# A change to a kernel

A Trainium2 kernel in raw Bass. Each change is traced through the code before it is run; then its result is given, and at the end why.

## The inputs

From the reference program:

~~~python
kernel_name = 'mk_macaron_d2_jaxref_r8_d2c130'
~~~

The reference program's inputs, by name, type and shape:

~~~text
L0_attn_x: float32 [8, 512, 128]
L0_attn_W_in: float32 [400, 128]
L0_attn_conv_w: float32 [384, 4]
L0_attn_conv_b: float32 [384]
L0_attn_A_param: float32 [16]
L0_attn_dt_bias: float32 [16]
L0_attn_W_out: float32 [128, 128]
L0_ffn_w_gate: float32 [8, 128]
L0_ffn_W1: float32 [8, 128, 512]
L0_ffn_b1: float32 [8, 512]
L0_ffn_W2: float32 [8, 512, 128]
L0_ffn_b2: float32 [8, 128]
L1_attn_W_q: float32 [128, 128]
L1_attn_W_k: float32 [128, 128]
L1_attn_W_v: float32 [128, 128]
L1_ffn_wqkv: float32 [2, 128, 1536]
L1_ffn_q_scale: float32 [2, 64]
L1_ffn_k_scale: float32 [2, 64]
L1_ffn_wo: float32 [2, 512, 128]
L1_ffn_ln_g: float32 [2, 128]
L1_ffn_ln_b: float32 [2, 128]
L1_ffn_w1: float32 [2, 128, 682]
L1_ffn_b1: float32 [2, 682]
L1_ffn_w2: float32 [2, 341, 128]
L1_ffn_b2: float32 [2, 128]
~~~

## The kernel

This version passes the check below. Parts that the changes do not touch are left out, as marked.

~~~python
import math
from contextlib import ExitStack
import numpy as np
import concourse.bass as bass
from concourse import mybir
F32 = mybir.dt.float32
F32R = mybir.dt.float32r
BF16 = mybir.dt.bfloat16
ALU = mybir.AluOpType
ACT = mybir.ActivationFunctionType
AX = mybir.AxisListType
P = 128
NB = 8
T = 512
TT = T // P
NE = 8
HC = 4
# ... lines 18 to 20 left out
WIN = 64
NW = T // WIN
HP = 4
NHD = 8
DH = 64
HID = 341
MC = 3
MW = 114
LN_EPS = 1e-5
MASKED = -1e30
TOP = 2
HALVES = 2
NH_SEQ = NB // HALVES
# ... lines 34 to 38 left out
RING = 4
REGION = CAP + P
ROWS = NE * REGION + P
# ... lines 42 to 50 left out
START = 1
# ... lines 52 to 56 left out
    def sem(self, name):
        self.sems.append(self.nc.alloc_semaphore(name=name))
        return self.sems[-1]
# ... lines 60 to 77 left out
    for raw, hi, lo in pairs:
# ... lines 79 to 84 left out
def store_phase(nc, m, out):
    with Phase(nc) as c:
        xout = c.enter_context(nc.sbuf_tensor("out_tokens", [P, NB * TT, P], F32))
        turned = c.sem("out_turned")
        ready = c.sem("out_ready")
# ... lines 90 to 93 left out
        def _(pe):
            for b in range(NB):
                if b >= 2:
                    pe.wait_ge(ready, b - 1)
                for t in range(TT):
                    col = b * T + t * P
                    tr = pe.transpose(m.ps[:, b % 2, t * P:(t + 1) * P], m.x[:, col:col + P], m.ident[:])
# ... lines 101 to 113 left out
class Norm:
    def __init__(self, nc, c, m, name, cb, vb, shift=False, switch=False, own=True):
# ... lines 116 to 118 left out
        self.sq, self.rstd, self.out = sb("sq"), sb("rstd"), sb("xn")
        sem = lambda n: c.sem(f"{name}_{n}")
        self.taken, self.centred, self.squared = sem("taken"), sem("centred"), sem("squared")
        self.varied, self.logged, self.scaled, self.normed = sem("varied"), sem("logged"), sem("scaled"), sem("normed")
        self.zeroed = sem("zeroed")
    def start(self, eng):
        if self.shift:
            eng.memset(self.xs[P // 2:, 0:1], 0.0).then_inc(self.zeroed, 1)
            eng.wait_ge(self.zeroed, START + 1)
    def take(self, eng, n, src, b, after=None):
# ... lines 129 to 134 left out
    def centre(self, pe, n, src=None):
        if src is None:
            pe.wait_ge(self.taken, START + (n + 1) * (1 + self.shift))
        pe.wait_ge(self.normed, START + n)
        pe.matmul(self.m.ps[:, self.cb, :], self.m.center[:], self.xs[:] if src is None else src, start=True,
                  stop=True).then_inc(self.centred, 1)
    def square(self, act, n):
        act.wait_ge(self.centred, START + n + 1)
        act.wait_ge(self.varied, START + n)
        act.activation(self.sq[:], self.m.ps[:, self.cb, :], ACT.Square).then_inc(self.squared, 1)
    def variance(self, pe, n):
        pe.wait_ge(self.squared, START + n + 1)
        pe.wait_ge(self.logged, START + n)
        pe.matmul(self.m.ps[:, self.vb, :], self.m.mean_of[:], self.sq[:], start=True, stop=True).then_inc(self.varied, 1)
    def scale(self, act, n):
# ... lines 150 to 152 left out
        act.wait_ge(self.normed, START + n)
        act.activation(self.rstd[:], self.m.ps[:, self.vb, :], ACT.Ln, bias=self.m.eps[:, 0:1]).then_inc(self.logged, 1)
        act.wait_ge(self.logged, START + n + 1)
        act.activation(self.rstd[:], self.rstd[:], ACT.Exp, scale=-0.5).then_inc(self.scaled, 1)
    def norm(self, dve, n, out=None):
        dve.wait_ge(self.scaled, START + n + 1)
        dve.tensor_tensor(self.out[:] if out is None else out, self.m.ps[:, self.cb, :], self.rstd[:],
                          ALU.mult).then_inc(self.normed, 1)
def held(nc, engine, table, lo, n, top):
    return nc.values_load_multi_w_load_instructions(
        table[0:1, bass.ds(lo, n)], engines=(engine,), min_val=0, max_val=top,
# ... lines 164 to 181 stand in the diff
        sb = lambda n, s, d=F32: c.enter_context(nc.sbuf_tensor(f"{name}_{n}", s, d))
        sem = lambda n: c.sem(f"{name}_{n}")
        xs = sb("xs", [P, RING, GROUP, WIDE])
# ... lines 185 to 193 left out
        scattered = [c.zero_sem(f"{name}_scattered{h}") for h in range(HALVES)]
# ... lines 195 to 198 left out
        sums, nmean, spread = sb("sums", [P, NB * TT]), sb("nmean", [P, NB * TT]), sb("spread", [P, NB * TT])
        spread_log, rstd = sums, sb("rstd", [P, NB * TT])
        squares = [t[:, i, :, :] for t in (xh, xl) for i in range(2)]
        gap, weight = sb("gap", [P, NB * TT, NE]), sb("weight", [P, NB * TT, NE])
        peak, second, marked_at = sb("peak", [P, MOST]), sb("second", [P, MOST]), sb("marked_at", [P, MOST])
        vote, rest = sb("vote", [P, MOST, NE]), sb("rest", [P, MOST, NE])
        picked = sb("picked", [P, TOP, NB * TT, NE])
        chosen, before = sb("chosen", [P, PAD + MOST, NE], BF16), sb("before", [P, 2, PAD + MOST, NE], BF16)
# ... lines 207 to 209 left out
        total, rtotal, pos = sb("total", [P, NB * TT]), spread, sb("pos", [P, MOST, NE])
        base = sb("base", [P, HALVES, NE])
        one_row = lambda n, s: sb(n, [1, HALVES] + s)
# ... lines 213 to 215 left out
        over = spent[:].rearrange("o h s e -> o (h s e)")[:, :HALVES * NE * CAP // P].rearrange("o (h e s) -> o h e s", h=HALVES, e=NE)
        past = m.x[0:1, NB * T:NB * T + HALVES * LATE * NE].rearrange("o (h s e) -> o h s e", h=HALVES, e=NE)
        owner, skipped, row = one_row("owner", [LATE]), one_row("skipped", [LATE]), one_row("row", [LATE])
        tails = sb("tails", [1, NE], mybir.dt.int32)
        turned, kept, scored, meaned, squared, logged, deviated = (
# ... lines 221 to 227 stand in the diff
            tokens = bench[:].rearrange("p (s d) -> p s d", d=P)
            raw1 = [route.xt[:, k, NH_SEQ:, :, :].rearrange("q n t d -> q (n t d)")[:, :NE // 2 * T].rearrange("q (e t) -> q e t", t=T)
                    for k in range(TOP)]
# ... lines 231 to 237 left out
            primed, blanked, gate_done, gate_kept, hi_done, lo_done = (
                sem(n) for n in ("primed", "blanked", "gate_done", "gate_kept", "hi_done", "lo_done"))
        block = c.block()
        parts = [slice(e, e + PART) for e in range(0, NE, PART)]
        half_of = lambda t, e: t[e.start // (NE // 2)][:, e.start % (NE // 2):e.start % (NE // 2) + e.stop - e.start]
        raw1_of, raw2_of = lambda e: half_of(raw1, e), lambda e: half_of(raw2, e)
        by_tile = lambda lo, hi: slice(lo * TT, hi * TT)
# ... lines 245 to 287 stand in the diff
                for t in range(GROUP):
                    tr = pe.transpose(m.ps[:, XB, t * P:(t + 1) * P], xs[:, k % RING, t, :P], m.ident[:])
                tr.then_inc(x_turned, 1)
            def up(i, q, e):
# ... lines 292 to 295 left out
                flat = lambda t: t[:].rearrange("p e t -> p (e t)")[:, cols]
                k, t = q // GROUP, q % GROUP
                mm3(pe, m.ps[:, UB[q % 2], :], (xh[:, k % 2, t, :], xl[:, k % 2, t, :]),
                    (flat(w.w1h), flat(w.w1l))).then_inc(up_done, 1)
            def turn_g(i, q):
                pe.wait_ge(gelued, START + ROUND * i + q + 1)
                pe.wait_ge(gl_done, START + ROUND * i + q - 1)
                for k in range(HC):
                    tr = pe.transpose(m.ps[:, GB[q % 2], k * P:(k + 1) * P], g[:, q % 2, k, :], m.ident[:])
                tr.then_inc(g_turned, 1)
            def down(i, q, e):
                pe.wait_ge(gl_done, START + ROUND * i + q + 1)
                pe.wait_ge(y_done, START + ROUND * i + q - 1)
                bank = m.ps[:, YB[q % 2], :]
                flat = w.w2[:].rearrange("p e k s d -> p (e k s d)")
                for k in range(HC):
                    at = lambda n: flat[:, bass.ds(e * (HC * 2 * P) + k * 2 * P, n)]
                    pe.matmul(bank[:, :2 * P], gh[:, q % 2, k, :], at(2 * P), start=k == 0, stop=False)
                    mm = pe.matmul(bank[:, :P], gl[:, q % 2, k, :], at(P), start=False, stop=k == HC - 1)
                mm.then_inc(down_done, 1)
            def round_of(i, first=False, upto=ROUND):
                es = held(nc, mybir.EngineType.PE, route.owner, ROUND * i, upto + GROUP, NE - 1)
                for q in range(upto):
# ... lines 319 to 321 left out
                    if q >= 2 or not first:
                        turn_g(i, q - 2)
                    if q >= 3 or not first:
                        down(i, q - 3, es[q - 3 + GROUP])
            if first:
                pe.wait_ge(gate_in, START + 32)
                pe.matmul(m.ps[:, CB, :NE], m.center[:], w.gate[:], start=True, stop=True).then_inc(gate_done, 1)
# ... lines 329 to 353 stand in the diff
            turn_x(0, 0)
            round_of(0, first=True)
            with pe.Fori(0, NR - 1) as b:
# ... lines 357 to 365 left out
            for n in range(NB):
                pe.wait_ge(summed, START + n + 1)
                if n >= len(BACK):
                    pe.wait_ge(x_done, START + n - len(BACK) + 1)
                for t in range(TT):
                    tr = pe.transpose(m.ps[:, BACK[n % 2], t * P:(t + 1) * P], acc[:, n % 2, t, :], m.ident[:])
                tr.then_inc(back, 1)
        @block.scalar
        def _(act):
            def keep(b):
# ... lines 376 to 382 stand in the diff
                    at = b * TT + t
                    sq = act.activation(squares[b % NH_SEQ][:, t, :], source(b)[:, t, :], ACT.Square, bias=nmean[:, at:at + 1],
# ... lines 385 to 397 stand in the diff
                act.activation(route.xt[:, 1, b, :, :P], route.xt[:, 0, b, :, :P], ACT.Copy).then_inc(doubled, 1)
            def weight_uppers():
                for i, e in enumerate(parts):
                    act.wait_ge(w1_in[i], START + 16)
                    act.activation(w.w1h[:, e, :], raw1_of(e), ACT.Copy).then_inc(hi_done, 1)
                    act.wait_ge(w2_in[i], START + 16 * PART)
                    act.activation(w.w2[:, e, :, 0, :], raw2_of(e), ACT.Copy).then_inc(hi_done, 1)
            if first:
# ... lines 406 to 414 left out
            if first:
                act.wait_ge(gate_done, START + 1)
                act.activation(w.gate_c[:], m.ps[:, CB, :NE], ACT.Copy).then_inc(gate_kept, 1)
                act.wait_ge(blanked, START + 2)
# ... lines 419 to 444 stand in the diff
            def gelu(i, q):
                act.wait_ge(biased, START + ROUND * i + q + 1)
                act.wait_ge(g_turned, START + ROUND * i + q - 1)
                act.activation(g[:, q % 2, :, :].rearrange("p k d -> p (k d)"), pre[:, q % 2, :], ACT.Gelu).then_inc(gelued, 1)
            def upper(i, q):
                act.wait_ge(g_turned, START + ROUND * i + q + 1)
                act.wait_ge(down_done, START + ROUND * i + q - 1)
                act.activation(gh[:, q % 2, :, :].rearrange("p k d -> p (k d)"), m.ps[:, GB[q % 2], :],
                               ACT.Copy).then_inc(gh_done, 1)
            def round_of(i, first=False, upto=ROUND):
# ... lines 455 to 477 left out
        def _(dve):
            count = [0]
            def step(ins_, wait=True):
                ins_.then_inc(chain, 1)
                count[0] += 1
                if wait:
                    dve.wait_ge(chain, START + count[0])
            def means(b):
                at = by_tile(b, b + 1)
                if first:
                    dve.wait_ge(tok_in[b], START + 16)
                else:
                    dve.wait_ge(turned, START + b + 1)
# ... lines 491 to 509 stand in the diff
                wide = lambda t: t.unsqueeze(2).to_broadcast([P, n, NE])
                step(dve.scalar_tensor_tensor(out=v, in0=z, scalar=0.0, in1=order, op0=ALU.is_ge, op1=ALU.mult))
                step(dve.tensor_reduce(at, v, AX.X, ALU.max))
                step(dve.tensor_tensor(won[:, 0], v, wide(at), ALU.is_equal))
                step(dve.scalar_tensor_tensor(out=r, in0=won[:, 0], scalar=MASKED, in1=z, op0=ALU.mult, op1=ALU.add))
                step(dve.tensor_reduce(second[:, :n], r, AX.X, ALU.max))
                step(dve.tensor_tensor(r, r, wide(second[:, :n]), ALU.is_ge))
                step(dve.tensor_tensor(v, r, order, ALU.mult))
                step(dve.tensor_reduce(at, v, AX.X, ALU.max))
                step(dve.tensor_tensor(won[:, 1], v, wide(at), ALU.is_equal))
                if i:
                    dve.wait_ge(ranked, START + i)
                step(dve.tensor_tensor(chosen[:, PAD:PAD + n, :], won[:, 0], won[:, 1], ALU.add))
                part = chosen
                for j, s in enumerate(strides(n)):
                    part, last = before[:, j % 2, :, :], part
                    sm = dve.tensor_tensor(part[:, PAD:PAD + n, :], last[:, PAD:PAD + n, :], last[:, PAD - s:PAD - s + n, :], ALU.add)
# ... lines 527 to 532 stand in the diff
                step(dve.tensor_reduce(total[:], weight[:], AX.X, ALU.add), False)
                step(dve.tensor_tensor(given, picked[:], weight[:].unsqueeze(1).to_broadcast([P, TOP, NB * TT, NE]), ALU.mult))
                step(dve.reciprocal(rtotal[:], total[:]), False)
                step(dve.tensor_reduce(gsum[:], given, AX.X, ALU.add))
                for k in range(TOP):
                    step(dve.scalar_tensor_tensor(out=route.share[:, :, k, :], in0=gsum[:, k, :].rearrange("p (b t) -> p b t", t=TT),
# ... lines 539 to 557 stand in the diff
                for k in range(TOP):
                    ix = dve.tensor_copy(route.index[:, lo:hi, k, :], place[:, k, :n].rearrange("p (b t) -> p b t", t=TT))
                ix.then_inc(indexed, 1)
            def marks(h):
                lo, hi = h * NH_SEQ, (h + 1) * NH_SEQ
                step(dve.memset(route.xt[:, :, lo:hi, :, P:], 0.0))
                for k in range(TOP):
                    ids = m.ids[:, (k * NB + lo) * TT:(k * NB + hi) * TT].rearrange("q (n t o) -> q n t o", t=TT, o=1)
                    mk = dve.tensor_copy(route.xt[:, k, lo:hi, :, P:P + 1], ids)
                mk.then_inc(marked, 1)
            def tables():
                flat = lambda t: t[:].rearrange("o h e -> o (h e)")
# ... lines 570 to 575 left out
                dve.tensor_copy(tails[:], base[0:1, 1, :]).then_inc(tailed, 1)
# ... lines 577 to 604 left out
                dve.tensor_copy(route.owner[:, GROUP + EARLY:], owner[:, 1, :]).then_inc(tabled, 1)
            def weight_lowers():
                for i, e in enumerate(parts):
                    dve.wait_ge(hi_done, START + 2 * i + 1)
                    dve.tensor_tensor(w.w1l[:, e, :], raw1_of(e), w.w1h[:, e, :], ALU.subtract).then_inc(lo_done, 1)
                    dve.wait_ge(hi_done, START + 2 * i + 2)
                    dve.tensor_tensor(w.w2[:, e, :, 1, :], raw2_of(e), w.w2[:, e, :, 0, :], ALU.subtract).then_inc(lo_done, 1)
            if first:
                dve.memset(m.blank[:], 0.0).then_inc(blanked, 1)
                dve.memset(m.eps[:], LN_EPS)
                dve.memset(m.ones_bf[:], 1.0)
                dve.memset(m.mean_of[:], 1.0 / P).then_inc(blanked, 1)
            step(dve.memset(chosen[:, :PAD, :], 0.0), False)
            step(dve.memset(before[:, :, :PAD, :], 0.0), False)
# ... lines 619 to 626 stand in the diff
                dve.wait_ge(low_in, START + 16)
                dve.tensor_copy(m.low_bf[:], raw_low).then_inc(primed, 1)
                dve.wait_ge(primed, START + 1)
# ... lines 630 to 654 stand in the diff
                weight_lowers()
                dve.wait_ge(lo_done, START + 2 * len(parts))
# ... lines 657 to 662 stand in the diff
            def keep_x(i, k):
                dve.wait_ge(xh_done, START + RING * i + k + 1)
                dve.tensor_copy(goal[:, bass.ds(ROUND * i + GROUP * k, GROUP)], xs[:, k % RING, :, P]).then_inc(aimed, 1)
                dve.tensor_tensor(xl[:, k % 2, :, :].rearrange("p t d -> p (t d)"), m.ps[:, XB, :],
                                  xh[:, k % 2, :, :].rearrange("p t d -> p (t d)"), ALU.subtract).then_inc(split, 1)
# ... lines 668 to 671 left out
            def lower(i, q):
                dve.wait_ge(gh_done, START + ROUND * i + q + 1)
                dve.tensor_tensor(gl[:, q % 2, :, :].rearrange("p k d -> p (k d)"), m.ps[:, GB[q % 2], :],
                                  gh[:, q % 2, :, :].rearrange("p k d -> p (k d)"), ALU.subtract).then_inc(gl_done, 1)
# ... lines 676 to 705 left out
            def add(n):
                dve.wait_ge(back, START + n + 1)
                xb = m.x[:, n * T:(n + 1) * T]
                dve.tensor_tensor(xb, m.ps[:, BACK[n % 2], :], xb, ALU.add).then_inc(x_done, 1)
# ... lines 710 to 720 left out
        def _(pool):
            def send_x(n, k, t):
                pool.indirect_dma_start(
                    x_sorted[:, :], bass.IndirectOffsetOnAxis(ap=route.index[:, n, k, t:t + 1], axis=0),
                    route.xt[:, k, n, t, :], None).then_inc(scattered[n // NH_SEQ], 16)
            def send_y(q):
                pool.wait_ge(aimed, START + q // GROUP + 1)
                pool.wait_ge(y_done, START + q + 1)
# ... lines 729 to 747 stand in the diff
                if n >= NH_SEQ + 2:
# ... lines 749 to 754 stand in the diff
                pool.wait_ge(scattered[1], 16 * TOP * TT * (n - NH_SEQ + 1))
            for q in range(sent, NTILE):
                send_y(q)
        @block.sync
        def _(sp):
            def load(n, at):
                if n == EARLY // GROUP:
                    sp.wait_ge(scattered[1], 16 * TOP * TT * (NB - NH_SEQ))
# ... lines 763 to 766 left out
                for t in range(GROUP):
                    sp.dma_start(xs[:, n % RING, t, :], x_sorted[bass.ds(at[t], P), :]).then_inc(x_in[n % RING], 16)
# ... lines 769 to 777 left out
            if first:
                sp.dma_start(m.ident[:], consts["ident"]).then_inc(ident_in, 16)
                for b in range(NB):
                    sp.dma_start(tokens[:, b * TT:(b + 1) * TT, :], x_in_hbm[b].rearrange("(t p) d -> p t d", p=P)).then_inc(tok_in[b], 16)
                for i, e in enumerate(parts):
                    sp.dma_start(raw1_of(e), consts["L0_ffn_W1"][e].rearrange("e d h -> d e h")).then_inc(w1_in[i], 16)
                    for k in range(e.start, e.stop):
                        sp.dma_start(raw2_of(slice(k, k + 1))[:, 0, :, :], consts["L0_ffn_W2"][k].rearrange("(k p) d -> p k d", p=P)).then_inc(w2_in[i], 16)
                sp.dma_start(w.b2[:], consts["b2_flat"].to_broadcast([P, NE * P])).then_inc(bias_in, 16)
                sp.dma_start(w.b1[:], consts["b1_flat"].to_broadcast([P, NE * T])).then_inc(bias_in, 16)
                sp.wait_ge(blanked, START + 3)
                sp.dma_start(x_sorted[NE * REGION:, :], m.blank[:]).then_inc(spare_out, 16)
            sp.wait_ge(tailed, START + 1)
            at = held(nc, mybir.EngineType.SP, tails, 0, NE, ROWS - P)
            for e in range(NE):
                sp.dma_start(x_sorted[bass.ds(at[e], P), :], m.blank[:]).then_inc(m.tail_out, 16)
# ... lines 794 to 806 left out
    route.index, route.share = sb("index", [P, NB, TOP, TT], mybir.dt.uint32), sb("share", [P, NB, TOP, TT])
    route.owner, route.rows = sb("owner", [1, NTILE + GROUP], mybir.dt.int32), sb("rows", [1, NTILE + GROUP], mybir.dt.int32)
# ... lines 809 to 817 left out
    w.b1, w.gate, w.gate_c = sb("b1", [P, NE * T]), sb("w_gate", [P, NE]), sb("gate_c", [P, NE])
    w.b2 = sb("b2", [P, NE * P])
    return w
def ssm_phase(nc, m, ins, route):
    with Phase(nc) as c:
        sb = lambda n, s, d=F32: c.enter_context(nc.sbuf_tensor(f"ssm_{n}", s, d))
        sem = lambda n: c.sem(f"ssm_{n}")
        DTB, ZB = 2, 3
        CONV = (4, 5, 7)
        XB = [4, 5]
# ... lines 828 to 838 left out
        raw = sb("raw", [P, 3, T + 3])
# ... lines 840 to 848 left out
        ins_in, zeroed, stepped, conved = sem("ins_in"), sem("zeroed"), sem("stepped"), sem("conv_in")
        chain, absd, exped, logged, curves = sem("chain"), sem("absd"), sem("exped"), sem("logged"), sem("curves")
# ... lines 851 to 872 left out
        def _(pe):
# ... lines 874 to 896 left out
            first = lns[0]
# ... lines 898 to 977 left out
            def step(ins_):
                ins_.then_inc(chain, 1)
                count[0] += 1
                dve.wait_ge(chain, START + count[0])
# ... lines 982 to 1093 left out
    m.both_bf, m.masks = sb("both_bf", [P, P], BF16), sb("masks_bf", [P, 2, T], BF16)
# ... lines 1095 to 1105 left out
def gated_setup_phase(nc, m, ws, ins):
    WAYS, WB = 3, 0
    with Phase(nc) as c:
        sb = lambda n, s, d=F32: c.enter_context(nc.sbuf_tensor(f"last_{n}", s, d))
        sem = lambda n: c.sem(f"last_{n}")
# ... lines 1111 to 1113 left out
        scales, lnw, b1 = sb("qk_scales", [P, 2, 4, DH]), sb("ln_w", [P, 2, 2]), sb("b1_raw", [P, 2, 2 * MC])
# ... lines 1115 to 1138 left out
        def _(pool):
            def weights(l):
                w, raw, raw1 = ws[l], raws[:, l, :], raw1s[:, l, :]
# ... lines 1142 to 1155 left out
        def _(dve):
# ... lines 1157 to 1164 left out
            for k in range(2):
                for r in range(2):
                    rows = slice(r * WIN, (r + 1) * WIN)
                    dve.tensor_copy(m.both_bf[rows, k * WIN:(k + 1) * WIN], m.ident[rows, rows])
            w, raw, raw1 = ws[0], raws[:, 0, :], raw1s[:, 0, :]
# ... lines 1170 to 1187 left out
        def _(pe):
            def bias(l):
# ... lines 1190 to 1192 left out
                for i in range(2 * MC):
                    lo = (i // MC) * HID + (i % MC) * MW
                    n = min(MW, HID - (i % MC) * MW)
                    at = l * 2 * MC + i
                    mm = pe.matmul(m.ps[:n, WB, at:at + 1], raw1s[:, l, lo:lo + n], lnw[:, l, 1:2], start=True, stop=True)
# ... lines 1198 to 1213 left out
def macaron_phase(nc, m, app, ws, route):
    A, K, S, O, V, F, G = 0, 1, 2, 4, 5, 6, 7
# ... lines 1216 to 1218 left out
    H2 = 2
# ... lines 1220 to 1223 left out
    with Phase(nc) as c:
        name = f"mac{app}"
        sb = lambda n, s, d=F32: c.enter_context(nc.sbuf_tensor(f"{name}_{n}", s, d))
        sem = lambda n: c.sem(f"{name}_{n}")
# ... lines 1228 to 1231 left out
        sums, squares = (spare[:, i * T:(i + 2) * T].rearrange("q (k t) -> q k t", k=2) for i in (4, 6))
        ss, rn, rc = sb("ss", [P, 2, NHD]), sb("rn", [P, 2, NHD]), sb("rc", [P, 2, NHD])
        qkn = sb("qkn", [P, 2, 2, T])
        qt, kt = sb("qt", [P, HP, P]), sb("kt", [P, HP, WIN + T])
        v, v_even = sb("v", [P, NT, NHD, DH]), sb("v_even", [P, NT, NHD, DH])
        probs, nmax = sb("probs", [P, H2, HP, P]), sb("nmax", [P, H2, HP])
        psum, prec = sb("psum", [P, H2, HP]), sb("prec", [P, H2, HP])
        pts, ot = sb("pts", [P, H2, T]), sb("ot", [P, HP, P])
# ... lines 1240 to 1243 left out
        zeroed, blanked = sem("zeroed"), sem("blanked")
        taken, hi_done, split = sem("taken"), sem("hi_done"), sem("split")
        qk_projected, v_projected = sem("qk_projected"), sem("v_projected")
# ... lines 1247 to 1253 stand in the diff
        pv_done, ot_kept, y_done, u_done, v_kept = sem("pv_done"), sem("ot_kept"), sem("y_done"), sem("u_done"), sem("v_kept")
        v_copied = [sem(f"v_copied{t}") for t in range(NT)]
        f_taken, f_centred, f_squared, f_varied = sem("f_taken"), sem("f_centred"), sem("f_squared"), sem("f_varied")
# ... lines 1257 to 1264 left out
        def _(pe):
# ... lines 1266 to 1284 left out
            def turn_qk(k, t):
# ... lines 1286 to 1289 left out
                pe.wait_ge(normed, START + k + 1)
                for which, kept, done in ((1, kt_kept, k_turned), (0, qt_kept, q_turned)):
                    if not live(k + 1):
                        pe.wait_ge(kept, START + k)
                    for p in range(HP):
                        tr = pe.transpose(m.ps[:, A + which, p * P:(p + 1) * P], qkn[:, t % 2, which, p * P:(p + 1) * P], m.ident[:])
                    tr.then_inc(done, 1)
# ... lines 1297 to 1311 stand in the diff
                        pe.matmul(m.ps[:WIN, S + r, :], m.both_bf[rows, :WIN], m.masks[rows, 1, :], start=False, stop=True,
                                  skip_group_check=True)
                for p in range(HP):
                    for k in range(2):
                        for r in range(H2):
                            rows = slice(DH * r, DH * r + DH)
                            lo = t * P + k * WIN
                            mm = pe.matmul(m.ps[k * WIN:(k + 1) * WIN, S + r, p * P:(p + 1) * P],
                                           qt[rows, p, k * WIN:(k + 1) * WIN], kt[rows, p, lo:lo + 2 * WIN],
                                           start=False, stop=True, skip_group_check=True)
                mm.then_inc(sim_done, 1)
            def turn_probs(n, r):
# ... lines 1324 to 1326 left out
                for p in range(HP):
                    tr = pe.transpose(m.ps[:, S + r, p * P:(p + 1) * P], probs[:, r, p, :], m.ident[:])
                tr.then_inc(pt_done[r], 1)
            def values(k, j, t):
# ... lines 1331 to 1337 left out
                for p in range(HP):
                    for half in range(2):
                        for r in range(H2):
                            cols = slice(p * P + half * WIN, p * P + (half + 1) * WIN)
                            mm = pe.matmul(m.ps[r * DH:(r + 1) * DH, O, cols], (v_even, v)[half][:, t, H2 * p + r, :],
                                           pts[:, r, cols], start=True, stop=True)
                mm.then_inc(pv_done, 1)
            def output(k, j, lay):
# ... lines 1346 to 1349 left out
                for p in range(HP):
                    mm = pe.matmul(m.ps[:, O, :P], wo[:, p, :], ot[:, p, :], start=(p == 0), stop=(p == HP - 1))
                mm.then_inc(y_done, 1)
# ... lines 1353 to 1373 left out
            def down(j, lay):
# ... lines 1375 to 1380 left out
                for i in range(MC):
                    mm = pe.matmul(m.ps[:, G, :], w.w2[:width[i], i, :], prod[:width[i], i, :], start=(i == 0), stop=(i == MC - 1))
# ... lines 1383 to 1425 left out
        def _(act):
# ... lines 1427 to 1440 left out
            def keep_v(k, j, t):
# ... lines 1442 to 1444 left out
                if live(k - NT):
                    act.wait_ge(pv_done, PV_BASE + k - NT + 1)
                    last, at = (j, t - 3) if t == 3 else (j - 1, t + 1)
# ... lines 1448 to 1548 left out
            def norms(k):
                if not live(k):
                    return
                dve.wait_ge(squared, START + k + 1)
                dve.wait_ge(ss_logged, START + k)
                dve.tensor_reduce(ss[:], squares[:].rearrange("q k (h d) -> q k h d", d=DH), AX.X, ALU.add).then_inc(ss_done, 1)
# ... lines 1555 to 1793 left out
def global_phase(nc, m, ins):
    with Phase(nc) as c:
        sb = lambda n, s, d=F32: c.enter_context(nc.sbuf_tensor(f"glob_{n}", s, d))
        sem = lambda n: c.sem(f"glob_{n}")
        ln = Norm(nc, c, m, "glob_ln", 0, 1)
        raw = sb("raw", [P, 3, P])
# ... lines 1800 to 1805 left out
        squared, v_kept, ss_done, ss_logged, rn_done = sem("squared"), sem("v_kept"), sem("ss_done"), sem("ss_logged"), sem("rn_done")
        k_scaled, q_scaled, feated, x_done = sem("k_scaled"), sem("q_scaled"), sem("feated"), sem("x_done")
        block = c.block()
        Q, K, V, SS = 2, 3, 4, 5
# ... lines 1810 to 1907 left out
    k["before"] = np.tile((e[None, :] < e[:, None]).astype(np.float32), (P, 1, 1))
# ... lines 1909 to 1924 left out
    first = np.where((key >= q) & (key < WIN), MASKED, 0.0)
    k["masks"] = np.tile(np.stack([later, first], 1), (P // WIN, 1, HP)).astype(np.float32)
# ... lines 1927 to 1931 left out
    base = (half + f32(0.4 * DH)) / f32(1.4 * DH)
# ... lines 1933 to 1947 left out
        m.eps, m.before = sb("eps", [P, 1]), sb("before", [P, NE, NE])
        m.ps = c.enter_context(nc.psum_tensor("banks", [P, 8, T], F32))
        m.base0, m.steps = sb("base0", [P, HALVES, NE]), sb("steps", [P, CAP // P + LATE])
        m.low_bf, m.ones_bf = sb("low_bf", [P, P], BF16), sb("ones_bf", [P, P], BF16)
# ... lines 1952 to 1997 left out
        lo = (i // MC) * HID + (i % MC) * MW
# ... lines 1999 to 2018 left out
~~~

## The check

Each version is built for the chip and then run in the instruction-level simulator with its race detector on. The run must end, and the outputs must be finite and agree with the reference within bounds. A version can fail by a data race, a semaphore race, a deadlock, NaN or inf, wrong values, a read of memory that it has not written, or a refusal by the build. The simulator fills memory that was never written with NaN and refuses most reads of bytes that still belong to an earlier tile.

## Change 1, to the kernel above

~~~diff
--- before.py
+++ after.py
@@ -164,18 +164,16 @@
         skip_runtime_bounds_check_because="the table is made of counts that the shapes bound")[1]
 def moe_phase(nc, m, app, w, route, x_sorted, y_tokens, x_in_hbm, consts):
     XB, UB, GB, YB = 0, [1, 2], [3, 4], [5, 6]
-    TURNS, LB, PB, CB, BACK = 4, (4, 7), (5, 6), 6, (7, 0)
+    TURN, SB, CB, BACK = (0, 1, 2, 3, 5, 6), (4, 7), 6, (7, 0)
     ROUND = RING * GROUP
     NR, ODD = NTILE // ROUND, NTILE % ROUND
     ahead = lambda q, upto: q % GROUP == 1 and (upto == ROUND or q // GROUP + 1 < upto // GROUP)
     PART = 2
-    GROUPS = [(0, 1), (1, NH_SEQ), (NH_SEQ, NB)]
-    HALF = GROUPS.index((NH_SEQ, NB))
-    AT = [sum((hi - lo) * TT * NE + NE for lo, hi in GROUPS[:i]) for i in range(len(GROUPS))]
-    MOST = max(hi - lo for lo, hi in GROUPS) * TT
+    SCALED = [(0, 1), (1, NH_SEQ), (NH_SEQ, NB)]
+    MOST = NH_SEQ * TT
+    AT = MOST * NE
     PAD = MOST // 2
     strides = lambda n: [1 << j for j in range((n - 1).bit_length())]
-    group_of = [i for i, (lo, hi) in enumerate(GROUPS) for b in range(lo, hi)]
     first = app == 0
     with Phase(nc) as c:
         name = f"moe{app}"
@@ -221,7 +219,7 @@
             sem(n) for n in ("turned", "kept", "scored", "meaned", "squared", "logged", "deviated"))
         peeled, exped, selected, ranked, indexed, normed, doubled = (
             sem(n) for n in ("peeled", "exped", "selected", "ranked", "indexed", "normed", "doubled"))
-        tailed, tabled, marked, chain = sem("tailed"), sem("tabled"), sem("marked"), sem("chain")
+        tailed, tabled, marked, chain, scaled = sem("tailed"), sem("tabled"), sem("marked"), sem("chain"), sem("scaled")
         acc = pre.rearrange("p i (t d) -> p i t d", d=P)
         first_done, summed, back, x_done = sem("first_done"), sem("summed"), sem("back"), sem("x_done")
         if first:
@@ -245,43 +243,38 @@
         def source(b):
             if first:
                 return tokens[:, b * TT:(b + 1) * TT, :]
-            return m.ps[:, b % TURNS, :].rearrange("p (t d) -> p t d", d=P)
+            return m.ps[:, TURN[b % len(TURN)], :].rearrange("p (t d) -> p t d", d=P)
         @block.tensor
         def _(pe):
             def turn(b):
                 if first:
                     pe.wait_ge(tok_in[b], START + 16)
-                    if b >= TURNS:
-                        pe.wait_ge(kept, START + b - TURNS + 1)
-                elif b >= TURNS:
-                    pe.wait_ge(normed, START + b - TURNS + 1)
+                    if b >= len(TURN):
+                        pe.wait_ge(kept, START + b - len(TURN) + 1)
+                elif b >= len(TURN):
+                    pe.wait_ge(normed, START + b - len(TURN) + 1)
                 for t in range(TT):
                     col = b * T + t * P
-                    tr = pe.transpose(m.ps[:, b % TURNS, t * P:(t + 1) * P], tokens[:, b * TT + t, :] if first else m.x[:, col:col + P],
+                    tr = pe.transpose(m.ps[:, TURN[b % len(TURN)], t * P:(t + 1) * P], tokens[:, b * TT + t, :] if first else m.x[:, col:col + P],
                                       m.ident[:])
                 tr.then_inc(turned, 1)
             def score(b):
                 if first:
                     pe.wait_ge(kept, START + b + 1)
-                i = group_of[b]
-                if i >= len(LB):
-                    pe.wait_ge(peeled, START + i - len(LB) + 1)
                 for t in range(TT):
-                    at = (b * TT + t) * NE
-                    mm = pe.matmul(m.ps[:, LB[i % len(LB)], at:at + NE], m.x[:, b * T + t * P:b * T + (t + 1) * P], w.gate_c[:],
+                    at = (b % NH_SEQ * TT + t) * NE
+                    mm = pe.matmul(m.ps[:, SB[b // NH_SEQ], at:at + NE], m.x[:, b * T + t * P:b * T + (t + 1) * P], w.gate_c[:],
                                    start=True, stop=True)
                 mm.then_inc(scored, 1)
             def ranks(i):
-                n = (GROUPS[i][1] - GROUPS[i][0]) * TT
-                bank, to = PB[i % len(PB)], AT[i] + n * NE
+                n = MOST
+                to = AT + n * NE
                 flat = lambda t, lo: t[:, lo:lo + n, :].rearrange("q t e -> q (t e)")
                 sums = before[:, (len(strides(n)) - 1) % 2, :, :]
                 pe.wait_ge(selected, START + i + 1)
-                if i >= len(PB):
-                    pe.wait_ge(indexed, START + i - len(PB) + 1)
-                pe.matmul(m.ps[:, bank, AT[i]:to], m.low_bf[:], flat(chosen, PAD), start=True, stop=False)
-                pe.matmul(m.ps[:, bank, AT[i]:to], m.ones_bf[:], flat(sums, PAD - 1), start=False, stop=True)
-                pe.matmul(m.ps[:, bank, to:to + NE], m.ones_bf[:], sums[:, PAD + n - 1, :], start=True, stop=True).then_inc(ranked, 1)
+                pe.matmul(m.ps[:, SB[i], AT:to], m.low_bf[:], flat(chosen, PAD), start=True, stop=False)
+                pe.matmul(m.ps[:, SB[i], AT:to], m.ones_bf[:], flat(sums, PAD - 1), start=False, stop=True)
+                pe.matmul(m.ps[:, SB[i], to:to + NE], m.ones_bf[:], sums[:, PAD + n - 1, :], start=True, stop=True).then_inc(ranked, 1)
             def turn_x(i, k):
                 pe.wait_ge(x_in[k % RING], START + 16 * GROUP * (i + k // RING + 1))
                 pe.wait_ge(split, START + RING * i + k)
@@ -329,25 +322,29 @@
                 pe.wait_ge(ident_in, START + 16)
                 pe.wait_ge(gate_kept, START + 1)
             turn(0)
-            turn(1)
-            score(0)
-            turn(2)
-            score(1)
-            turn(3)
-            score(2)
             if first:
-                pe.wait_ge(primed, START + 1)
-            ranks(0)
-            score(3)
-            turn(4)
+                for b in range(1, NB):
+                    turn(b)
+                    score(b - 1)
+                    if b == NB - 2:
+                        pe.wait_ge(primed, START + 1)
+                        ranks(0)
+                score(NB - 1)
+            else:
+                for b in range(NH_SEQ):
+                    score(b)
+                turn(1)
+                for b in range(NH_SEQ, NB):
+                    score(b)
+                for b in range(2, len(TURN)):
+                    turn(b)
+                ranks(0)
+                turn(NB - 2)
             ranks(1)
-            for b in range(NH_SEQ + 1, NB):
-                turn(b)
-                score(b - 1)
-            score(NB - 1)
-            ranks(HALF)
+            if not first:
+                turn(NB - 1)
             pe.wait_ge(normed, START + NB)
-            pe.wait_ge(indexed, START + len(GROUPS))
+            pe.wait_ge(indexed, START + HALVES)
             pe.wait_ge(tabled, START + 1)
             if first:
                 pe.wait_ge(lo_done, START + 2 * len(parts))
@@ -376,7 +373,7 @@
                 if not first:
                     return
                 act.wait_ge(turned, START + b + 1)
-                act.activation(m.x[:, b * T:(b + 1) * T], m.ps[:, b % TURNS, :], ACT.Copy).then_inc(kept, 1)
+                act.activation(m.x[:, b * T:(b + 1) * T], m.ps[:, TURN[b % len(TURN)], :], ACT.Copy).then_inc(kept, 1)
             def deviations(b):
                 act.wait_ge(meaned, START + b + 1)
                 for t in range(TT):
@@ -385,13 +382,13 @@
                                         accum_out=spread[:, at:at + 1])
                 sq.then_inc(squared, 1)
             def scales(i):
-                at = by_tile(*GROUPS[i])
-                act.wait_ge(squared, START + GROUPS[i][1])
+                at = by_tile(*SCALED[i])
+                act.wait_ge(squared, START + SCALED[i][1])
                 act.activation(spread_log[:, at], spread[:, at], ACT.Ln, bias=m.eps[:, 0:1], scale=1.0 / P).then_inc(logged, 1)
                 act.wait_ge(logged, START + i + 1)
                 act.activation(rstd[:, at], spread_log[:, at], ACT.Exp, scale=-0.5).then_inc(deviated, 1)
             def weigh():
-                act.wait_ge(peeled, START + len(GROUPS))
+                act.wait_ge(scaled, START + 1)
                 act.activation(weight[:], gap[:], ACT.Exp).then_inc(exped, 1)
             def double(b):
                 act.wait_ge(normed, START + b + 1)
@@ -419,26 +416,29 @@
             keep(0)
             deviations(0)
             scales(0)
+            if not first:
+                double(0)
             for b in range(1, NH_SEQ):
                 keep(b)
                 deviations(b)
             scales(1)
-            double(0)
-            keep(4)
-            keep(5)
-            double(1)
-            keep(6)
-            keep(7)
-            double(2)
-            double(3)
+            if first:
+                for b in range(NH_SEQ, NB):
+                    keep(b)
+                double(0)
+            else:
+                for b in range(1, NH_SEQ):
+                    double(b)
             for b in range(NH_SEQ, NB):
                 deviations(b)
-            scales(HALF)
+            scales(2)
             if first:
+                for b in range(1, NH_SEQ):
+                    double(b)
                 weight_uppers()
-            weigh()
             for b in range(NH_SEQ, NB):
                 double(b)
+            weigh()
             def keep_x(i, k):
                 act.wait_ge(x_turned, START + RING * i + k + 1)
                 act.activation(xh[:, k % 2, :, :].rearrange("p t d -> p (t d)"), m.ps[:, XB, :], ACT.Copy).then_inc(xh_done, 1)
@@ -491,19 +491,15 @@
                 step(dve.tensor_reduce(sums[:, at], source(b), AX.X, ALU.add))
                 dve.tensor_scalar(nmean[:, at], sums[:, at], -1.0 / P, None, ALU.mult).then_inc(meaned, 1)
             def gates(i):
-                lo, hi = GROUPS[i]
-                n = (hi - lo) * TT
+                lo, hi = i * NH_SEQ, (i + 1) * NH_SEQ
                 z = gap[:, by_tile(lo, hi), :]
+                raw = m.ps[:, SB[i], :MOST * NE].rearrange("p (t e) -> p t e", e=NE)
                 dve.wait_ge(scored, START + hi)
-                dve.wait_ge(deviated, START + i + 1)
-                step(dve.tensor_tensor(z, m.ps[:, LB[i % len(LB)], lo * TT * NE:hi * TT * NE].rearrange("p (t e) -> p t e", e=NE),
-                                       rstd[:, by_tile(lo, hi)].unsqueeze(2).to_broadcast([P, n, NE]), ALU.mult))
-                step(dve.tensor_reduce(peak[:, :n], z, AX.X, ALU.max))
-                dve.tensor_tensor(z, z, peak[:, :n].unsqueeze(2).to_broadcast([P, n, NE]), ALU.subtract).then_inc(peeled, 1)
+                step(dve.tensor_reduce(peak[:], raw, AX.X, ALU.max))
+                dve.tensor_tensor(z, raw, peak[:].unsqueeze(2).to_broadcast([P, MOST, NE]), ALU.subtract).then_inc(peeled, 1)
                 dve.wait_ge(peeled, START + i + 1)
             def select(i):
-                lo, hi = GROUPS[i]
-                n = (hi - lo) * TT
+                lo, hi, n = i * NH_SEQ, (i + 1) * NH_SEQ, MOST
                 z, v, r, at = gap[:, by_tile(lo, hi), :], vote[:, :n, :], rest[:, :n, :], marked_at[:, :n]
                 won = picked[:, :, by_tile(lo, hi), :]
                 order = m.order[:].unsqueeze(1).to_broadcast([P, n, NE])
@@ -527,6 +523,9 @@
                     if s != strides(n)[-1]:
                         step(sm)
                 sm.then_inc(selected, 1)
+            def scale_gaps():
+                dve.wait_ge(deviated, START + len(SCALED))
+                dve.tensor_tensor(gap[:], gap[:], rstd[:].unsqueeze(2).to_broadcast([P, NB * TT, NE]), ALU.mult).then_inc(scaled, 1)
             def shares():
                 dve.wait_ge(exped, START + 1)
                 dve.wait_ge(normed, START + NB)
@@ -539,19 +538,19 @@
                                                   scalar=0.5, in1=rtotal[:].rearrange("p (b t) -> p b t", t=TT),
                                                   op0=ALU.mult, op1=ALU.mult), k == TOP - 1)
             def norms(b):
+                dve.wait_ge(deviated, START + [lo <= b < hi for lo, hi in SCALED].index(True) + 1)
                 for t in range(TT):
                     at = b * TT + t
                     xn = dve.tensor_scalar(route.xt[:, 0, b, t, :P], source(b)[:, t, :], nmean[:, at:at + 1], rstd[:, at:at + 1],
                                            ALU.add, ALU.mult)
                 xn.then_inc(normed, 1)
             def positions(i):
-                lo, hi = GROUPS[i]
+                lo, hi, n = i * NH_SEQ, (i + 1) * NH_SEQ, MOST
                 at, filled_to = by_tile(lo, hi), base[:, 0, :]
-                n = (hi - lo) * TT
                 dve.wait_ge(ranked, START + i + 1)
-                step(dve.tensor_tensor(pos[:, :n, :], m.ps[:, PB[i % len(PB)], AT[i]:AT[i] + n * NE].rearrange("p (t e) -> p t e", e=NE),
+                step(dve.tensor_tensor(pos[:, :n, :], m.ps[:, SB[i], AT:AT + n * NE].rearrange("p (t e) -> p t e", e=NE),
                                        filled_to.unsqueeze(1).to_broadcast([P, n, NE]), ALU.add))
-                step(dve.tensor_tensor(base[:, lo // NH_SEQ, :], m.ps[:, PB[i % len(PB)], AT[i] + n * NE:AT[i] + (n + 1) * NE], filled_to, ALU.add), False)
+                step(dve.tensor_tensor(base[:, i, :], m.ps[:, SB[i], AT + n * NE:AT + (n + 1) * NE], filled_to, ALU.add), False)
                 step(dve.tensor_tensor(got[:, :, :n, :], picked[:, :, at, :], pos[:, :n, :].unsqueeze(1).to_broadcast([P, TOP, n, NE]),
                                        ALU.mult))
                 step(dve.tensor_reduce(place[:, :, :n], got[:, :, :n, :], AX.X, ALU.add))
@@ -619,8 +618,8 @@
             step(dve.memset(route.owner[:, :GROUP], 0), False)
             step(dve.memset(route.rows[:, :GROUP], 0), False)
             means(0)
-            means(1)
             if first:
+                means(1)
                 dve.wait_ge(order_in, START + 32)
             step(dve.tensor_copy(base[:, 0, :], m.base0[:, 1, :]), False)
             if first:
@@ -630,25 +629,29 @@
                 dve.wait_ge(ids_in, START + 16)
                 dve.tensor_copy(m.blank[:, P:P + 1], m.ids[:, PAIRS // P:]).then_inc(blanked, 1)
             marks(0)
-            means(2)
+            if first:
+                means(2)
+                means(3)
             gates(0)
             select(0)
             norms(0)
-            means(3)
             positions(0)
             gates(1)
             select(1)
-            norms(1)
+            if first:
+                for b in range(NH_SEQ, NB):
+                    means(b)
+            else:
+                for b in range(1, NH_SEQ):
+                    means(b)
             positions(1)
-            norms(2)
-            norms(3)
-            for b in range(NH_SEQ, NB):
-                means(b)
-            gates(HALF)
-            select(HALF)
-            positions(HALF)
+            for b in range(1, NH_SEQ):
+                norms(b)
             if first:
                 dve.wait_ge(rest_in, START + 32)
+            else:
+                for b in range(NH_SEQ, NB):
+                    means(b)
             tables()
             dve.memset(m.x[:, NB * T:], 0.0)
             if first:
@@ -657,6 +660,7 @@
             marks(1)
             for b in range(NH_SEQ, NB):
                 norms(b)
+            scale_gaps()
             shares()
             if first:
                 dve.wait_ge(bias_in, START + 32)
@@ -729,19 +733,18 @@
                 pool.indirect_dma_start(
                     y_tokens[:, :], bass.IndirectOffsetOnAxis(ap=goal[:, q:q + 1], axis=0),
                     y[:, q % ROUND, :], None, bounds_check=PAIRS - 1, oob_is_err=False).then_inc(y_out[q % ROUND], 16)
-            for i, (lo, hi) in enumerate(GROUPS[:HALF]):
-                pool.wait_ge(indexed, START + i + 1)
-                pool.wait_ge(marked, START + 1)
-                for n in range(lo, hi):
-                    pool.wait_ge(normed, START + n + 1)
-                    for t in range(TT):
-                        send_x(n, 0, t)
-                    pool.wait_ge(doubled, START + n + 1)
-                    for t in range(TT):
-                        send_x(n, 1, t)
+            pool.wait_ge(scored, START + NB)
+            pool.wait_ge(indexed, START + 1)
+            pool.wait_ge(marked, START + 1)
+            for n in range(NH_SEQ):
+                pool.wait_ge(normed, START + n + 1)
+                for t in range(TT):
+                    send_x(n, 0, t)
+                pool.wait_ge(doubled, START + n + 1)
+                for t in range(TT):
+                    send_x(n, 1, t)
             pool.wait_ge(scattered[0], 16 * TOP * TT * NH_SEQ)
-            pool.wait_ge(indexed, START + len(GROUPS))
-            pool.wait_ge(doubled, START + NB)
+            pool.wait_ge(indexed, START + HALVES)
             pool.wait_ge(marked, START + 2)
             sent = 0
             for n in range(NH_SEQ, NB):
@@ -749,6 +752,7 @@
                     for q in range(GROUP):
                         send_y(sent + q)
                     sent += GROUP
+                pool.wait_ge(doubled, START + n + 1)
                 for k in range(TOP):
                     for t in range(TT):
                         send_x(n, k, t)
@@ -1247,7 +1251,7 @@
         rotated, squared, added = sem("rotated"), sem("squared"), sem("added")
         ss_done, ss_logged, rn_done, clipped, normed = sem("ss_done"), sem("ss_logged"), sem("rn_done"), sem("clipped"), sem("normed")
         q_turned, k_turned, qt_kept, kt_kept = sem("q_turned"), sem("k_turned"), sem("qt_kept"), sem("kt_kept")
-        sim_done, maxed = sem("sim_done"), [sem(f"maxed{r}") for r in range(H2)]
+        ready, sim_done, maxed = sem("ready"), sem("sim_done"), [sem(f"maxed{r}") for r in range(H2)]
         exped, recip = [sem(f"exped{r}") for r in range(H2)], [sem(f"recip{r}") for r in range(H2)]
         shared = [sem(f"shared{r}") for r in range(H2)]
         pt_done, pt_kept = [sem(f"pt_done{r}") for r in range(H2)], [sem(f"pt_kept{r}") for r in range(H2)]
@@ -1297,15 +1301,18 @@
             def sims(n, t):
                 if not live(n):
                     return
+                pe.wait_ge(zeroed, START + 2)
                 if live(n - 1):
                     for r in range(H2):
                         pe.wait_ge(pt_kept[r], START + n)
                 pe.wait_ge(qt_kept, START + n + 1)
                 pe.wait_ge(kt_kept, START + n + 1)
-                pe.wait_ge(zeroed, START + 2)
-                for r in range(H2):
-                    rows = slice(DH * r, DH * r + DH)
-                    pe.matmul(m.ps[:, S + r, :], m.both_bf[rows, :], m.masks[rows, 0, :], start=True, stop=True)
+                if t == 0:
+                    pe.sem_inc(ready, 1)
+                for k in range(2):
+                    for r in range(H2):
+                        rows, at = slice(DH * r, DH * r + DH), slice(k * WIN, (k + 1) * WIN)
+                        pe.matmul(m.ps[at, S + r, :], m.both_bf[rows, at], m.masks[rows, 0, :], start=True, stop=True)
                 if t == 0:
                     for r in range(H2):
                         rows = slice(DH * r, DH * r + DH)
~~~

### Trace

1. The diff in order.
- Constants: `TURN = (0,1,2,3,5,6)`, `SB = (4,7)`, `SCALED` for three scale groups, `MOST = 16`, `AT = 128`.
- New semaphore `scaled`.
- PE: `turn`, `score` and `ranks` change banks and waits, and the order is split by `first`; the final wait becomes `indexed >= START+2`.
- ACT: `keep` bank, `scales`, `weigh` on `scaled`, and the order of the doubles.
- DVE: `gates` works on raw scores; new `scale_gaps`; `norms` waits on `deviated`; `positions` and the order change.
- Pool: waits on `scored`, `indexed`, `doubled`.
- Macaron: semaphore `ready`, earlier `zeroed` wait, mask matmul split in two column halves.

2. Banks of `score` and `ranks`. NH_SEQ=4, TT=4, NE=8. Scores of half 0 fill bank 4 columns 0 to 127, half 1 bank 7. Ranks go to 128..255, totals to 256..263, below 512. `gates(0)` reads bank 4 after `scored >= START+4`, when PE writes only bank 7 and turn banks. `ranks(0)` waits `selected >= START+1`, which DVE raises after reading the raw scores. The Trainium skill's PSUM page says a start clears only written bits, not data, so consumed scores and the finished rank group survive the third start. `ranks(1)` in bank 7 waits `selected >= START+2`. No two engines meet in a bank here.

3. Can a turn overwrite live data when `first` is false? `turn(6)` goes to bank 0 after `normed >= START+1`. `norms(0)` first waits `deviated >= START+1`, hence after ACT's `deviations(0)` read. `turn(7)` goes to bank 1 after `normed >= START+2`; `norms(1)` waits `deviated >= START+2`, which needs squared 4. Both readers are done.

4. Same for `first`. `turn(6)` and `turn(7)` wait `kept` 1 and 2; only ACT reads those banks. Bank 6 holds the gate result until `gate_kept`, which PE waits for before `turn(0)`; `turn(5)` comes later. Closed.

5. Does the non-first order deadlock? PE: turn 0, scores 0..3, turn 1, scores 4..7, turns 2..5, ranks 0, turn 6, ranks 1, turn 7. DVE: means 0, gates 0, select 0, norms 0 (ACT's `scales(0)` needs only block 0), positions 0 (ranks 0 comes before turn 6), gates 1, select 1, means 1..3 (turned up to 4), positions 1 (turn 6 needs normed 1, done), norms 1..3, means 4..7 (turn 7 needs normed 2, done), tables, norms 4..7 on deviated 3. ACT: double 0 needs normed 1, deviations 1..3, `scales(1)`, double 1..3 need norms 1..3, then deviations 4..7. DVE's means 4..7 do not wait for ACT. No cycle.

6. And `first`? PE reaches `ranks(0)` after `score(5)`, needing kept 6; ACT keeps 4..7 after `scales(1)`, which needs means 0..3, issued before gates 0. `gates(1)` needs scored 8, thus kept 8; fine. Means 4..7 precede positions 1, and ACT's deviations 4..7 follow double 0. `weight_lowers` waits `hi_done`; ACT reaches `weight_uppers` after `scales(2)` and double 1..3, all available. Then norms 4..7 free doubles 4..7, and `scale_gaps` frees `weigh`. No cycle.

7. Raw weights lie in the upper half of `route.xt`. `marks(1)` and norms 4..7 still follow `lo_done >= START+2*len(parts)`, and doubles 4..7 follow uppers and normed. The reuse stays ordered.

8. Is unscaled gap right? `rstd` is positive, so the top two are unchanged; `z >= 0` marks the peak, where raw minus peak is 0. `scale_gaps` multiplies by `rstd` after deviated 3, before `weigh` via `scaled`. exp((raw-peak)*rstd) equals the old weight up to rounding. `select`'s reads of gap ended under `step` waits, and `peeled` orders each gap write before them.

9. `nmean` has no direct wait before `norms`. `deviated` implies `squared`, which implies `meaned`, for every block: indices 1 for b=0, 2 for 1..3, 3 for 4..7. This covers the stale-scalar hazard that the Trainium skill describes for VectorE.

10. Prefix sums: n=16, strides 1,2,4,8, PAD=8, last result in `before[:,1]`; `sums` picks (4-1)%2=1. `chosen` and `before` are rewritten for i=1 after `ranked >= START+1`. Base: i=0 updates `base[:,0]`, i=1 writes `base[:,1]` from it; the unwaited step is covered by the next chain wait.

11. `tables()` can now run beside ACT's deviations 4..7. It uses `spent` and other `one_row` shapes, `base`, and `m.x` beyond NB*T; ACT writes `xh`, `xl`, `spread`, `sums`, `rstd`. The line that defines `spent` and most of the body are left out; its four-dimensional shape "o h s e" fits a `one_row` buffer. `rtotal = spread` is written only in `shares`, after `exped`. No overlap is shown.

12. Pool. Lower half: `indexed` 1 now covers index blocks 0..3, marks by `marked` 1, data by `normed` and `doubled`. Upper: `indexed` 2, `marked` 2, `doubled >= n+1`, which follows normed n+1. The `scored` wait needs nothing from Pool. The expert rounds' PE start needs normed 8 and indexed 2, so banks 0..7 are free; `y_done` progress for `send_y` does not depend on a later send of the upper half beyond what held before.

13. Macaron masks. `both_bf` holds a 64x64 identity in each block. The old product covered 128 output partitions; the new one writes partitions 0..63 and 64..127 of bank S+r with `both_bf[rows, at]`, K=64, M=64. Each start clears only its own two quadrants by the skill's zero-region rule, before the accumulating matmuls. Row tile r stays with bank S+r, so two row tiles never share a bank. The operands start at 0 or 64, the same tiles as the sims themselves. Values equal.

14. `pe.sem_inc(ready, 1)` has no wait in the diff. An unwaited increment frees nobody early and blocks nobody; it sits in PE order before the block's end. The `Phase` clearing code is left out. The `zeroed` wait only moves earlier in the same stream.

15. Forecast: every bank reuse, rewritten buffer and order closes. The riskiest new access is `turn(7)` into bank 1 against the DVE and ACT reads, closed by `pe.wait_ge(normed, START + b - len(TURN) + 1)` with the new `deviated` wait in `norms`. Residual doubt lies in the unused `ready` and the hidden body of `tables`. A pass is expected.

Verdict before the run: it passes the check (chance of passing: 82 in 100).

### Result

The version passed the check. It also gave the right result on a Trainium2 chip.

## Why change 1 passed

A near version failed with a data race:

~~~text
PsumBankConflict: PSUM bank conflict (core 0): DVE READ(banks) and the earlier PE WRITE(banks) both use PSUM bank 4, partitions 0-31, and nothing orders them: the earlier instruction is PE instruction #45 and engine DVE is only synchronized with PE instructions through #37.
Prior Instruction I-191 :  PE Matmult out=[dt.float32@banks_set+2200:[[4096, 128], [1, 8]]] in=[dt.float32@gate_c_set:[[8, 128], [1, 8]], dt.float32@x_set+2432:[[5120, 128], [1, 128]]] start_tensor_calc=True stop_tensor_calc=True tile_size=(128, 128) tile_position=(0, 0)  update:S[moe0_scored]++1
[cut]
~~~

From that version to this one (the hunks that bear on the fault; 3 others are left out):

~~~diff
--- before.py
+++ after.py
@@ -165,5 +165,5 @@
 def moe_phase(nc, m, app, w, route, x_sorted, y_tokens, x_in_hbm, consts):
     XB, UB, GB, YB = 0, [1, 2], [3, 4], [5, 6]
-    TURN, SB, CB, BACK = (0, 1, 2, 3, 5, 6, 7), 4, 6, (7, 0)
+    TURN, SB, CB, BACK = (0, 1, 2, 3, 5, 6), (4, 7), 6, (7, 0)
     ROUND = RING * GROUP
     NR, ODD = NTILE // ROUND, NTILE % ROUND
@@ -263,19 +263,17 @@
                     pe.wait_ge(kept, START + b + 1)
                 for t in range(TT):
-                    at = (b * TT + t) * NE
-                    mm = pe.matmul(m.ps[:, SB, at:at + NE], m.x[:, b * T + t * P:b * T + (t + 1) * P], w.gate_c[:],
+                    at = (b % NH_SEQ * TT + t) * NE
+                    mm = pe.matmul(m.ps[:, SB[b // NH_SEQ], at:at + NE], m.x[:, b * T + t * P:b * T + (t + 1) * P], w.gate_c[:],
                                    start=True, stop=True)
                 mm.then_inc(scored, 1)
             def ranks(i):
                 n = MOST
-                to = AT[i] + n * NE
+                to = AT + n * NE
                 flat = lambda t, lo: t[:, lo:lo + n, :].rearrange("q t e -> q (t e)")
                 sums = before[:, (len(strides(n)) - 1) % 2, :, :]
                 pe.wait_ge(selected, START + i + 1)
-                if i == 1:
-                    pe.wait_ge(peeled, START + HALVES)
-                pe.matmul(m.ps[:, SB, AT[i]:to], m.low_bf[:], flat(chosen, PAD), start=True, stop=False)
-                pe.matmul(m.ps[:, SB, AT[i]:to], m.ones_bf[:], flat(sums, PAD - 1), start=False, stop=True)
-                pe.matmul(m.ps[:, SB, to:to + NE], m.ones_bf[:], sums[:, PAD + n - 1, :], start=True, stop=True).then_inc(ranked, 1)
+                pe.matmul(m.ps[:, SB[i], AT:to], m.low_bf[:], flat(chosen, PAD), start=True, stop=False)
+                pe.matmul(m.ps[:, SB[i], AT:to], m.ones_bf[:], flat(sums, PAD - 1), start=False, stop=True)
+                pe.matmul(m.ps[:, SB[i], to:to + NE], m.ones_bf[:], sums[:, PAD + n - 1, :], start=True, stop=True).then_inc(ranked, 1)
             def turn_x(i, k):
                 pe.wait_ge(x_in[k % RING], START + 16 * GROUP * (i + k // RING + 1))
@@ -494,5 +494,5 @@
                 lo, hi = i * NH_SEQ, (i + 1) * NH_SEQ
                 z = gap[:, by_tile(lo, hi), :]
-                raw = m.ps[:, SB, lo * TT * NE:hi * TT * NE].rearrange("p (t e) -> p t e", e=NE)
+                raw = m.ps[:, SB[i], :MOST * NE].rearrange("p (t e) -> p t e", e=NE)
                 dve.wait_ge(scored, START + hi)
                 step(dve.tensor_reduce(peak[:], raw, AX.X, ALU.max))
~~~

The tightest place is the moment DVE's `gates(0)` reads raw scores under `dve.wait_ge(scored, START + hi)`, hi=4, while PE continues scoring.

In the near version every score went to bank 4. The message's write, `banks_set+2200`, is 2048+152, column 152=(4·4+3)·8. Its input `x_set+2432` is 4·512+3·128. So it is the last matmul of `score(4)`. With the gate matmul as PE #1, nine four-instruction turns and scores end at #37 (`score(3)`), and `turn(5)` plus `score(4)` end at #45, as printed. The reader is likely `gates(0)`; the message does not name it.

Here `m.ps[:, SB[b // NH_SEQ], at:at + NE]` puts blocks 4 to 7 in bank 7, which also leaves `TURN`. Bank 4 receives no PE write after `score(3)` until `ranks(0)`, which waits `selected >= START+1`, after those reads. `ranks(1)` enters bank 7 only after `selected >= START+2`, and `positions(i)` waits `ranked`.

The deciding rule is in the message and the Trainium skill's PSUM page: two engines may not use one bank and quadrant unordered, even at disjoint columns. This version ran correctly on the chip; no chip run of the near one is shown.

The trace in hindsight. Step 2 decided it: half 0 scores in bank 4, half 1 in bank 7, ranks gated by `selected`. One slip there: "survive the third start" is false. `ranks(i)` has three matmuls but two with `start=True`; the third matmul holds the second start. The conclusion stands.

Steps 3 to 6 recount correctly: `turn(6)` into bank 0 after `normed` 1 or `kept` 1, `turn(7)` into bank 1 after 2. The final step named that reuse as the riskiest access, while the near version broke in the score bank.

Step 11 rested on the left-out body of `tables`, step 12 partly on unprinted `y_done` lines, and step 14 on unprinted clearing of `ready`. The pass settles these three doubts for the check, and the chip result was right too.

To carry over. When a change lets PE go on writing results while DVE reads an earlier part of them, check the bank of each later write against the read's semaphore value. Disjoint columns do not suffice; a separate bank or a wait does.
